# A change to a kernel

A Trainium2 kernel in Tile for eight cores. Each change is traced through the code before it is run; then its result is given, and at the end why.

## The inputs

From the reference program:

~~~python
kernel_name = 'mk_adj_resnorm_d4_adj_r2_50ebd6'
~~~

The reference program's inputs, by name, type and shape, before any split over the cores:

~~~text
x: bfloat16 [2048, 256]
adj: bfloat16 [2048, 2048]
L0_gnn_t: bfloat16 [1]
L0_gnn_weight: bfloat16 [256, 256]
L2_gnn_Wq: bfloat16 [256, 2048]
L2_gnn_Wk: bfloat16 [256, 2048]
L2_gnn_Wv: bfloat16 [256, 2048]
L2_gnn_Wout: bfloat16 [2048, 256]
L3_gnn_weight: bfloat16 [256, 256]
L3_gnn_bias: bfloat16 [256]
~~~

## The kernel

This version passes the check below. Parts that the changes do not touch are left out, as marked.

~~~python
import numpy as np
import ml_dtypes
import concourse.bass as bass
import concourse.tile as tile
from concourse import mybir
BF = mybir.dt.bfloat16
F32 = mybir.dt.float32
ALU = mybir.AluOpType
ACTF = mybir.ActivationFunctionType
GROUPS = [list(range(8))]
EPS = 1e-5
ORD = [(rh, 2 * c2 + cc_) for c2 in range(4) for rh in range(2) for cc_ in range(2)]
# ... lines 13 to 16 left out
def kernel(tc, ins, outs):
# ... lines 18 to 28 left out
    def dep(later, earlier):
        tc.add_manual_dep(later.ins, earlier.ins.name,
                          mybir.DependencyInfo(mybir.DependencyClass.Sync, mybir.DependencyReason.DATA),
                          reason="dma order")
    with tc.sbuf_pool(name="sb", bufs=1) as sb, tc.sbuf_pool(name="wk", bufs=3) as wk, \
            tc.psum_pool(name="ps", bufs=1) as ps:
        def T(shape, name, dt=BF, tag=None):
            return sb.tile(shape, dt, name=name, tag=tag or name)
        def bank(tag, dt=F32, bufs=1):
            return ps.tile([128, 512] if dt == F32 else [128, 1024], dt, name=f"bank_{tag}", tag=tag, bufs=bufs)
        pid = nc.sync.partition_id()
        ident = T([128, 128], "ident")
        adjR = [T([128, 2048], f"adjR{t}", tag="r3" + "ab"[t]) for t in range(2)]
        xs = T([128, 2, 8, 256], "xs", tag="r0")
        xo = T([128, 2, 256], "xo")
        W0 = T([128, 2, 256], "W0")
        W3 = T([128, 2, 256], "W3")
        tt = T([128, 1], "tt")
        Wq = T([128, 2, 2048], "Wq")
        Wk = T([128, 2, 2048], "Wk")
        Wv = T([128, 2, 2048], "Wv", tag="r4")
        Wo = T([128, 2, 256], "Wo")
        sel = T([128, 2, 4, 128], "sel")
# ... lines 52 to 80 stand in the diff
        ETg = [T([128, 8, 16, 64], f"ETg{q}") for q in range(4)]
        recvP = T([128, 8, 256], "recvP")
        recvA = T([128, 4, 256], "recvA")
        recvB = T([128, 4, 256], "recvB")
        x3s = T([128, 2, 256], "x3s")
        x3g = [T([128, w, 256], f"x3g{t}") for t, w in enumerate((8, 4, 4))]
        hs = T([128, 2, 256], "hs")
        cen = T([128, 2, 256], "cen")
        W3c = T([128, 2, 256], "W3c")
        epsb = T([128, 1], "epsb", F32)
        ys = T([128, 2, 256], "ys")
        yg = [T([128, 8, 256], f"yg{t}") for t in range(2)]
# ... lines 93 to 110 stand in the diff
        nc.gpsimd.memset(cen[:], -1.0 / 256.0)
        for k in range(2):
            blk = cen[:, k, k * 128:k * 128 + 128]
            nc.gpsimd.tensor_tensor(blk, blk, ident[:], ALU.add)
        ttf = T([128, 1], "ttf", F32)
        omt = T([128, 1], "omt", F32)
        def vec_copy(o, i):
            nc.vector.tensor_copy(o, i)
        def act_copy(o, i):
            nc.scalar.copy(o, i)
        def stats_a(v, lo=0, hi=128):
            st = wk.tile([128, 6], F32, name="ln_st")
            mv = wk.tile([128, 2], F32, name="ln_mv")
            rstd = wk.tile([128, 1], F32, name="ln_rstd")
            nc.vector.bn_stats(st[lo:hi], v)
            nc.vector.bn_aggr(mv[lo:hi], st[lo:hi])
            nc.vector.tensor_scalar(rstd[lo:hi], mv[lo:hi, 1:2], EPS, None, ALU.add)
            def fin():
                nc.gpsimd.tensor_tensor(rstd[lo:hi], rstd[lo:hi], mhalf[lo:hi, 0:1], ALU.pow)
                return mv[lo:hi, 0:1], rstd[lo:hi]
            return fin
        def stats_s(v, lo=0, hi=128, eps=None):
            st = wk.tile([128, 6], F32, name="ln_st")
            mv = wk.tile([128, 2], F32, name="ln_mv")
            rstd = wk.tile([128, 1], F32, name="ln_rstd")
            nc.vector.bn_stats(st[lo:hi], v)
            nc.vector.bn_aggr(mv[lo:hi], st[lo:hi])
            nc.scalar.activation(rstd[lo:hi], mv[lo:hi, 1:2], ACTF.Sqrt, bias=epsb[lo:hi] if eps is None else eps)
            def fin():
                nc.vector.reciprocal(rstd[lo:hi], rstd[lo:hi])
                return mv[lo:hi, 0:1], rstd[lo:hi]
            return fin
# ... lines 143 to 149 stand in the diff
                r = cc.remote_dma_broadcast_einops(dst, src, remote_sem=s, repeat=pat, **kw)
                cc.wait_inc(s, 16, acquire=[dst])
                return cc.last_trigger
            def exchange(dst, src):
                s = sem.pop(0)
                cc.remote_dma_broadcast_einops(dst, src, remote_sem=s, rearrange="R (S i) j d -> S (R i) j d")
                cc.wait_inc(s, 16, acquire=[dst])
            def exchange_rows(dst, srcs):
                s = sem.pop(0)
                for q, src in enumerate(srcs):
                    cc.remote_dma_broadcast_einops(dst[64 * q:64 * q + 64], src, remote_sem=s, rearrange="R (S i) j d -> S (i j) R d")
                cc.wait_inc(s, 16 * len(srcs), acquire=[dst])
            ET = mybir.EngineType
# ... lines 163 to 190 stand in the diff
                            nc.tensor.matmul(pz[2 * nt + dt][:, 0:128], lhsT=xs[:, rh, c, dt * 128:dt * 128 + 128],
                                             rhs=adjT[:, ORD.index((rh, c)), nt * 128:nt * 128 + 128],
                                             start=(rh == 0 and c == 0), stop=(rh == 1 and c == 7))
                def z_out(nt):
                    sl = slice(nt * 128, nt * 128 + 128)
                    for dt in range(2):
                        nc.vector.scalar_tensor_tensor(zT[:, dt, sl], pz[2 * nt + dt][:, 0:128], ttf[:], xoT[:, dt, sl], ALU.mult, ALU.add)
                def y_mm(nt):
                    py = bank("M") if nt == 0 else bank("O0")
                    nc.tensor.matmul(py[:, 0:256], lhsT=ident[:], rhs=xo[:, nt, :], start=True, stop=False)
                    for dt in range(2):
                        nc.tensor.matmul(py[:, 0:256], lhsT=zT[:, dt, nt * 128:nt * 128 + 128], rhs=W0[:, dt, :], start=False, stop=(dt == 1))
                    return py
                def exp_adj(q):
                    nc.scalar.activation(ETo[:, q], adjT[:, :, 64 * q:64 * q + 64], ACTF.Exp, scale=2.0, bias=esh[:])
                def mask_adj(q):
                    eq = wk.tile([128, 16, 64], BF, name="eq", bufs=1)
                    nc.vector.tensor_scalar(eq[:], adjT[:, :, 64 * q:64 * q + 64], 0.0, None, ALU.not_equal)
                    nc.vector.tensor_tensor(ETo[:, q], ETo[:, q], eq[:], ALU.mult)
                gat = []
# ... lines 211 to 226 stand in the diff
                            for dt in range(2):
                                o = cc_ * 512 + dpt * 256 + dt * 128
                                nc.tensor.transpose(pt[:, o:o + 128],
                                                    Wv[:, dt, c * 256 + dpt * 128:c * 256 + dpt * 128 + 128], ident[:])
                    ev(WvT[:, 2 * c2:2 * c2 + 2], pt[:].rearrange("p (c a b) -> p c a b", c=2, a=2))
# ... lines 232 to 238 stand in the diff
                        for dpt in range(2):
# ... lines 240 to 324 stand in the diff
                    lns.append((v, p1[nt], *[wk.tile([128, w], F32, name=nm) for w, nm in ((6, "ln_st"), (2, "ln_mv"), (1, "ln_rstd"))]))
                def l1_ops(nt):
                    v, p, st, mv, rstd = lns[nt]
                    nc.vector.reciprocal(rdeg[:, nt:nt + 1], p[:, 256:257])
                    yield
                    nc.vector.scalar_tensor_tensor(v[:], p[:, 0:256], rdeg[:, nt:nt + 1], x1s[:, nt, 0:256], ALU.mult, ALU.add)
                    yield
                    nc.vector.bn_stats(st[:], v[:])
                    yield
                    nc.vector.bn_aggr(mv[:], st[:])
                    yield
                    nc.vector.tensor_scalar(rstd[:], mv[:, 1:2], EPS, None, ALU.add)
                    nc.gpsimd.tensor_tensor(rstd[:], rstd[:], mhalf[:, 0:1], ALU.pow)
                    yield
                    norm(x2o[:, nt, :], v[:], mv[:, 0:1], rstd[:])
# ... lines 340 to 342 left out
                    next(g)
                x2p = []
                def x2_tr(nt):
                    pt = bank("A", BF, 3)
# ... lines 347 to 360 stand in the diff
                    for dt in range(2):
                        for k in range(2):
                            nc.tensor.matmul(pw[:, dt * 256:dt * 256 + 256], lhsT=cen[:, k, dt * 128:dt * 128 + 128],
                                             rhs=W3[:, k, :], start=(k == 0), stop=(k == 1))
                    return lambda: act_copy(W3c[:], pw[:].rearrange("p (a b) -> p a b", a=2))
                KT = [T([128, 8, 256], f"KT{t}", tag="r3" + "ab"[t]) for t in range(2)]
                QT = T([128, 2, 2048], "QT", tag="r2")
                Vp = [T([128, 8, 257], f"Vp{rh}", tag=f"rx{rh}") for rh in range(2)]
                for rh in range(2):
                    nc.gpsimd.memset(Vp[rh][:, :, 256:257], 1.0)
                def proj_t(W, dst, c2, dpt, ev):
                    pk = bank("A", F32, 3)
                    for cc_ in range(2):
                        c = 2 * c2 + cc_
                        for dt in range(2):
                            nc.tensor.matmul(pk[:, cc_ * 256:cc_ * 256 + 256],
                                             lhsT=W[:, dt, c * 256 + dpt * 128:c * 256 + dpt * 128 + 128],
                                             rhs=x2T[:, dt, :], start=(dt == 0), stop=(dt == 1))
# ... lines 379 to 411 stand in the diff
                x3o = T([128, 256], "x3o", F32)
                xb = T([128, 2, 256], "xb")
                x3T = T([128, 2, 128], "x3T")
                rd0 = T([128, 1], "rd0", F32)
# ... lines 416 to 423 left out
                def add_heads(pm, q):
                    rv = recvB if q == 3 else recvA
                    nc.tensor.matmul(pm[:, 0:256], lhsT=ident[:], rhs=x2o[:, 1, :], start=True, stop=False)
                    for j in range(4):
                        nc.tensor.matmul(pm[:, 0:256], lhsT=sel[:, q % 2, j, :], rhs=rv[:, j, :], start=False, stop=(j == 3))
                def add_heads_t(q, pts, ev):
                    b = q - 2
                    rv = recvB if b else recvA
                    rc = slice(64 * b, 64 * b + 64)
                    for dt in range(2):
                        dc = slice(dt * 128, dt * 128 + 128)
                        nc.tensor.matmul(pts[dt], lhsT=x2o[:, 1, dc], rhs=ident[:, rc], start=True, stop=False)
                        for j in range(4):
                            nc.tensor.matmul(pts[dt], lhsT=rv[:, j, dc], rhs=sel[:, b, j, rc], start=False, stop=(j == 3))
                    for dt in range(2):
                        ev(vT[b][:, dt, :], pts[dt])
                def residual(lo, hi, nt, v, m, r):
                    rs = wk.tile([128, 1], F32, name="rs")
                    nc.vector.tensor_tensor(rs[lo:hi], r, sdeg[lo:hi, nt:nt + 1], ALU.mult)
                    norm(x3o[lo:hi, :], v, m, rs[lo:hi])
                    nc.gpsimd.tensor_tensor(xb[lo:hi, nt, :], x3o[lo:hi, :], bs[lo:hi, nt, :], ALU.add)
                def x3_tr(nt, tag, hi=128):
                    pt = bank(tag, BF, 3 if tag == "A" else 1)
                    for dt in range(2):
                        nc.tensor.transpose(pt[:, dt * hi:dt * hi + hi], x3s[0:hi, nt, dt * 128:dt * 128 + 128], ident[0:hi, 0:hi])
                    act_copy(x3T[:, :, 0:hi], pt[:, 0:2 * hi].rearrange("p (a b) -> p a b", a=2))
                def times_w(aT, W, tag, lo=0, hi=128):
                    ph = bank(tag, F32, 3 if tag == "A" else 1)
                    for dt in range(2):
                        nc.tensor.matmul(ph[lo:hi, 0:256], lhsT=aT[:, dt, :], rhs=W[:, dt, :], start=(dt == 0), stop=(dt == 1))
                    return ph
                def send_h(piece):
                    if piece == 0:
                        gather(x3g[0][:], hs[:, 0, :], "R p d -> S p R d")
                    else:
                        gather(x3g[piece][:], hs[64 * piece - 64:64 * piece, 1, :], "R (k i) d -> S (R i) k d", sizes={"k": 4})
                def tail01():
                    add = nc.vector.tensor_tensor
                    add(hsum[:, 0:2], recvP[:, 0:2], recvP[:, 2:4], ALU.add)
                    yield
                    add(hsum[:, 2:4], recvP[:, 4:6], recvP[:, 6:8], ALU.add)
                    yield
                    add(hsum[:, 0:2], hsum[:, 0:2], hsum[:, 2:4], ALU.add)
                    add(hsum[:, 0], hsum[:, 0], x2o[:, 0, :], ALU.add)
                    yield
                    v = hsum[:, 0]
                    add(v, v, hsum[:, 1], ALU.add)
                    m, r = stats_a(v)()
                    yield
                    nc.vector.tensor_tensor(rd0[:], r, dis[:, 0:1], ALU.mult)
                    norm(x3s[:, 0, :], v, m, rd0[:])
                    yield
                    x3_tr(0, "A")
                    yield
                    act_copy(hs[:, 0, :], times_w(x3T, W3, "A")[:, 0:256])
                    send_h(0)
                    residual(0, 128, 0, v, m, r)
                def score(q, n, between=None):
                    rh, c = ORD[n]
                    S = bank("A", F32, 3)
                    for dpt in range(2):
                        nc.tensor.matmul(S[:], lhsT=KT[dpt][:, c, rh * 128:rh * 128 + 128],
                                         rhs=QT[:, dpt, q * 512:q * 512 + 512], start=(dpt == 0), stop=(dpt == 1))
                    ex = wk.tile([128, 512], BF, name="ex")
                    P = wk.tile([128, 512], BF, name="P", bufs=8)
                    nc.scalar.activation(ex[:], S[:], ACTF.Exp, scale=1.0 / 16.0)
                    if between:
                        between()
                    nc.vector.tensor_tensor(P[:].rearrange("p (r i) -> p r i", r=8), ex[:].rearrange("p (r i) -> p r i", r=8),
                                            ETg[q][:, :, n, :], ALU.mult)
                    return P
                fbS = fbA = fbT = PT = hsum = None
# ... lines 496 to 499 left out
                def range_check(qs):
                    w = 4 * len(qs)
                    r = rsum[:, qs[0]:qs[-1] + 1, :].rearrange("p q j -> p (q j)")
                    nc.vector.scalar_tensor_tensor(bad[:, 0:w], r, INV_LO, r, ALU.max, ALU.not_equal)
                    nc.vector.scalar_tensor_tensor(bad[:, w:2 * w], r, INV_HI, r, ALU.min, ALU.not_equal)
# ... lines 505 to 509 left out
                def pv1(q, n, P, j):
                    rh, c = ORD[n]
                    nc.tensor.matmul(Ob[q][j][:, 0:257], lhsT=P[:, j::4], rhs=Vp[rh][:, c, :], start=(n == 0), stop=(n == 15))
                def pv(q, n, P):
                    if n == 0:
                        Ob[q] = [bank(f"O{j}") for j in range(4)]
# ... lines 516 to 524 left out
                def normalise(q, j, dve=None):
                    o = partB[:, j, :] if q == 3 else partA[:, q, j, :]
                    rs = rsum[:, q, j:j + 1]
                    if j % 2 if dve is None else dve:
# ... lines 529 to 552 stand in the diff
                    mx = wk.tile([128, 1], F32, name="mx")
                    sm = wk.tile([128, 1], F32, name="sm")
                    nc.vector.tensor_reduce(mx[:], fbS[:], mybir.AxisListType.X, ALU.max)
                    nc.vector.tensor_scalar(mx[:], mx[:], -1.0, None, ALU.mult)
                    nc.scalar.activation(fbT[:], fbS[:], ACTF.Exp, bias=mx[:], accum_out=sm[:])
                    nc.vector.tensor_tensor(fbA[:, 1, :], fbT[:], fbA[:, 1, :], ALU.mult)
                    nc.vector.reciprocal(sm[:], sm[:])
                    for h in range(2):
                        pt = bank(tag, BF)
                        for k in range(8):
                            o = h * 1024 + k * 128
                            nc.tensor.transpose(pt[:, k * 128:k * 128 + 128], fbA[:, 1, o:o + 128], ident[:])
                        vec_copy(PT[:, 8 * h:8 * h + 8, :], pt[:].rearrange("p (k n) -> p k n", k=8))
                    O = bank(tag)
                    for k in range(16):
                        nc.tensor.matmul(O[:, 0:256], lhsT=PT[:, k, :], rhs=Vp[k % 2][:, k // 2, 0:256], start=(k == 0), stop=(k == 15))
                    o = partB[:, bass.ds(j, 1), :] if late else partA[:].rearrange("p q j d -> p (q j) d")[:, bass.ds(q * 4 + j, 1), :]
                    nc.vector.tensor_scalar(o, O[:, 0:256].rearrange("p (a d) -> p a d", a=1), sm[:], None, ALU.mult)
                def add_x3(jt):
                    nc.tensor.matmul(py[jt][:, 0:256], lhsT=ident[:], rhs=xb[:, jt, :], start=False, stop=(jt == 1))
# ... lines 573 to 579 stand in the diff
                    proj_t(Wk, KT, 0, dpt, act_copy if dpt else vec_copy)
                for dpt in range(2):
                    proj_q(0, dpt, act_copy if dpt else vec_copy)
                w3c_out()
                for rh in range(2):
                    proj_v(0, rh, act_copy if rh else vec_copy)
                bg = []
                def step():
# ... lines 588 to 590 left out
                            return
                        except StopIteration:
                            bg.pop(0)
                pend = []
# ... lines 595 to 601 stand in the diff
                    nc.gpsimd.tensor_tensor(dis[:], deg[:], mhalf[:], ALU.pow)
                    nc.gpsimd.tensor_tensor(sdeg[:], deg[:], phalf[:], ALU.pow)
                    nc.gpsimd.tensor_scalar(epsd[:], deg[:], EPS, None, ALU.mult)
                    for nt in range(2):
                        nc.gpsimd.tensor_scalar(bs[:, nt, :], biasb[:], sdeg[:, nt:nt + 1], None, ALU.mult)
                def branch_a():
                    nonlocal fbS, fbA, fbT, PT, hsum
                    fbS = T([128, 2048], "fbS", F32, tag="Wq")
                    fbA = T([128, 2, 2048], "fbA", tag="Wk")
# ... lines 611 to 619 stand in the diff
                for q in range(4):
                    for n in range(16):
                        if q == 0 and n in (3, 6, 9):
                            mask_adj(n // 3)
                            send_e(n // 3)
# ... lines 625 to 634 stand in the diff
                        if q == 0 and n == 10:
# ... lines 636 to 643 stand in the diff
                            late.append(nc.sync.dma_start(out=biasb[:], in_=ins["L3_gnn_bias"][None, :].to_broadcast([128, 256])))
                            for d in late:
                                dep(d, gat[-1])
                        if q == 0 and n == 15:
                            partA = T([128, 3, 4, 256], "partA", tag="r4")
                        if q < 3 and n in (12, 14):
                            proj_q(q + 1, (n - 12) // 2, vec_copy)
                        if q == 1 and n == 4:
                            csum = T([128, 256], "csum", F32)
                            nc.gpsimd.tensor_tensor(csum[:], adjC[:, 0, :], adjC[:, 1, :], ALU.add)
                            for kt in range(2, 16):
                                nc.gpsimd.tensor_tensor(csum[:], csum[:], adjC[:, kt, :], ALU.add)
                        pend.append((q, n, score(q, n, {(3, 3): check_a, (3, 5): branch_a}.get((q, n)))))
                        if q == 3 and n >= 14:
                            if n == 14:
                                step()
# ... lines 660 to 666 left out
                        if q == 3 and n == 7:
                            bg.append(tail01())
                        if n < 12:
                            step()
                while len(pend) > 1:
                    pv(*pend.pop(0))
                    step()
# ... lines 674 to 679 left out
                while bg:
                    step()
                pm2 = bank("M")
                add_heads(pm2, 2)
                range_check([3])
                py = [bank("A", F32, 3), bank("A", F32, 3)]
                pf = bank("A", F32, 3)
                count_bad(8, pf[0:1, 0:8])
                add_heads_t(2, [pm2[:, 256:320], pm2[:, 320:384]], act_copy)
                agg(0, 0, 0, 6)
                normalise(3, 1)
# ... lines 691 to 697 stand in the diff
                v2 = pm2[0:64, 0:256]
                m2, r2 = stats_a(v2, 0, 64)()
                h2 = times_w(vT[0], W3c, "A", 0, 64)
                nc.vector.tensor_scalar(hs[0:64, 1, :], h2[0:64, 0:256], r2, dis[0:64, 1:2], ALU.mult, ALU.mult)
                agg(0, 0, 6, 8)
                pm3 = bank("O2")
                add_heads(pm3, 3)
                v3 = pm3[64:128, 0:256]
                add_heads_t(3, [bank("O3")[:, 0:64], bank("O1")[:, 0:64]], act_copy)
                h3 = times_w(vT[1], W3c, "O0", 64, 128)
                fin3 = stats_s(v3, 64, 128)
                send_h(1)
                m3, r3 = fin3()
                nc.vector.tensor_scalar(hs[64:128, 1, :], h3[64:128, 0:256], r3, dis[64:128, 1:2], ALU.mult, ALU.mult)
                send_h(2)
                residual(0, 64, 1, v2, m2, r2)
                residual(64, 128, 1, v3, m3, r3)
                agg(1, 0)
                add_x3(0)
                for jt in range(2):
# ... lines 718 to 724 stand in the diff
                    norm(ys[:, jt, :], v, m, r)
                    gather(yg[jt][:], ys[:, jt, :], "R p d -> S p R d")
                    nc.sync.dma_start(out=ov[:, :, jt, :], in_=yg[jt][:])
~~~

## The check

Each version is built for the chip and then run in the instruction-level simulator with its race detector on. The run must end, and the outputs must be finite and agree with the reference within bounds. A version can fail by a data race, a semaphore race, a deadlock, NaN or inf, wrong values, a read of memory that it has not written, or a refusal by the build. The simulator fills memory that was never written with NaN and refuses most reads of bytes that still belong to an earlier tile. Tile gives a tile its slot at its first write; tiles of one tag take their slots in the order in which the code first writes them, while other ready work may be reordered; a deadlock over slots is found when the kernel is built.

## Change 1, to the kernel above

~~~diff
--- before.py
+++ after.py
@@ -52,29 +52,30 @@
         biasb = T([128, 256], "biasb")
         adj = ins["adj"]
         x = ins["x"]
-        xv = x[:, :].rearrange("(rh p c) d -> p rh c d", rh=2, c=8)
+        xv = x[:, :].rearrange("(p h c) d -> p h c d", h=2, c=8)
         nc.scalar.dma_start(out=ident[:], in_=ident_d[:, :])
         nc.scalar.dma_start(out=xs[:, 0, 0:4], in_=xv[:, 0, 0:4])
-        nc.scalar.dma_start(out=W0[:], in_=ins["L0_gnn_weight"][:, :].rearrange("(k p) e -> p k e", p=128))
-        nc.scalar.dma_start(out=tt[:], in_=ins["L0_gnn_t"][None, :].to_broadcast([128, 1]))
-        aown = adj[bass.ds(pid * 256, 256), :].rearrange("(t p) m -> t p m", t=2)
-        xown = x[bass.ds(pid * 256, 256), :].rearrange("(t p) m -> p t m", t=2)
+        nc.scalar.dma_start(out=xs[:, 0, 4:6], in_=xv[:, 0, 4:6])
+        aown = adj[bass.ds(pid * 256, 256), :].rearrange("(p t) m -> t p m", t=2)
+        xown = x[bass.ds(pid * 256, 256), :].rearrange("(p t) m -> p t m", t=2)
         for nt in range(2):
-            for h in range(2):
-                nc.sync.dma_start(out=adjR[nt][:, 1024 * h:1024 * h + 1024], in_=aown[nt][:, 1024 * h:1024 * h + 1024])
-        nc.sync.dma_start(out=xs[:, 0, 4:8], in_=xv[:, 0, 4:8])
+            nc.sync.dma_start(out=adjR[nt][:], in_=aown[nt])
+        nc.sync.dma_start(out=xs[:, 0, 6:8], in_=xv[:, 0, 6:8])
         nc.sync.dma_start(out=xs[:, 1], in_=xv[:, 1])
+        nc.sync.dma_start(out=tt[:], in_=ins["L0_gnn_t"][None, :].to_broadcast([128, 1]))
         nc.sync.dma_start(out=xo[:], in_=xown)
+        nc.sync.dma_start(out=W0[:], in_=ins["L0_gnn_weight"][:, :].rearrange("(k p) e -> p k e", p=128))
         nc.sync.dma_start(out=Wo[:], in_=ins["L2_gnn_Wout"][:, :].rearrange("(k p) e -> p k e", p=128))
         nc.sync.dma_start(out=Wv[:], in_=ins["L2_gnn_Wv"][:, :].rearrange("(k p) e -> p k e", p=128))
         wkv = ins["L2_gnn_Wk"][:, :].rearrange("(k p) e -> p k e", p=128)
         nc.sync.dma_start(out=Wk[:, :, 0:512], in_=wkv[:, :, 0:512])
-        wqv = ins["L2_gnn_Wq"][:, :].rearrange("(k p) e -> p k e", p=128)
-        nc.sync.dma_start(out=Wq[:, :, 0:1024], in_=wqv[:, :, 0:1024])
+        wqv = ins["L2_gnn_Wq"][:, :].rearrange("(k p) (v t e) -> t p k v e", p=128, v=4, t=2)
+        Wqv = Wq[:].rearrange("p k (v t e) -> p t k v e", v=4, t=2)
+        def load_wq(t):
+            return [nc.sync.dma_start(out=Wqv[:, t, k], in_=wqv[t][:, k]) for k in range(2)]
+        load_wq(0)
         nc.sync.dma_start(out=W3[:], in_=ins["L3_gnn_weight"][:, :].rearrange("(k p) e -> p k e", p=128))
-        late1 = [nc.sync.dma_start(out=Wq[:, :, 1024:2048], in_=wqv[:, :, 1024:2048]),
-                 nc.sync.dma_start(out=Wk[:, :, 512:2048], in_=wkv[:, :, 512:2048]),
-                 ]
+        late1 = [nc.sync.dma_start(out=Wk[:, :, 512:2048], in_=wkv[:, :, 512:2048])] + load_wq(1)
         x1s = T([128, 2, 258], "x1s")
         x1g = [T([128, 8, 258], f"x1g{t}", tag=f"rx{t}") for t in range(2)]
         ETo = T([128, 4, 16, 64], "ETo", tag="r5")
@@ -93,18 +94,20 @@
         wz = T([128, 512], "wz", tag="partB")
         nc.vector.memset(wz[:], 0.0)
         pw = bank("M")
-        for _ in range(9):
+        for _ in range(11):
             nc.tensor.matmul(pw[:], lhsT=wz[:, 0:128], rhs=wz[:], start=True, stop=True)
         mhalf = T([128, 2], "mhalf", F32)
         phalf = T([128, 2], "phalf", F32)
         esh = T([128, 1], "esh", F32)
         ones = T([128, 1], "ones")
         onesf = T([128, 1], "onesf", F32)
+        ones2 = T([128, 128], "ones2")
         nc.gpsimd.memset(mhalf[:], -0.5)
         nc.gpsimd.memset(phalf[:], 0.5)
         nc.gpsimd.memset(esh[:], ESHIFT)
         nc.gpsimd.memset(ones[:], 1.0)
         nc.gpsimd.memset(onesf[:], 1.0)
+        nc.gpsimd.memset(ones2[:], 1.0)
         nc.gpsimd.memset(x1s[:, :, 256:257], 1.0)
         nc.gpsimd.memset(x1s[:, :, 257:258], 0.0)
         nc.gpsimd.memset(epsb[:], EPS)
@@ -143,7 +146,7 @@
         def norm(o, v, m, r):
             return nc.vector.tensor_scalar(o, v, m, r, ALU.subtract, ALU.mult)
         shared = [g[:] for g in x1g] + [e[:] for e in ETg] + [recvP[:], recvA[:], recvB[:]] + [g[:] for g in x3g] + [g[:] for g in yg]
-        with tc.collective(replica_groups=GROUPS, shared_outs=shared, sems=15) as cc:
+        with tc.collective(replica_groups=GROUPS, shared_outs=shared, sems=17) as cc:
             sem = list(cc.sems)
             def gather(dst, src, pat, **kw):
                 s = sem.pop(0)
@@ -163,28 +166,43 @@
             with tc.manual_schedule(engines={ET.PE, ET.DVE, ET.Activation, ET.Pool}):
                 adjT = T([128, 16, 256], "adjT", tag="rA")
                 adjTv = adjT[:].rearrange("p (a r b) n -> p r a b n", a=4, r=2)
+                adjTi = adjT[:].rearrange("p (g e k t) n -> p t e g k n", g=2, e=2, k=2)
                 cnt = T([128, 2], "cnt", F32)
                 rcnt = T([128, 2], "rcnt", F32)
                 inc = T([128, 2, 2048], "inc", tag="r2")
+                sd = T([128, 2, 128], "sd", tag="x3T")
+                sB = T([128, 256], "sB", tag="ys")
                 xoT = T([128, 2, 256], "xoT", F32)
                 zT = T([128, 2, 256], "zT")
                 pz = [bank(f"O{i}") for i in range(4)]
                 def adj_tr(nt, rh, ev):
                     pt = bank("A", BF, 3)
                     for c in range(8):
-                        st = 1024 * rh + c
-                        nc.tensor.transpose(pt[:, c * 128:c * 128 + 128], adjR[nt][:, st: st + 1017: 8], ident[:])
+                        nc.tensor.transpose(pt[:, c * 128:c * 128 + 128], adjR[nt][:, 8 * rh + c::16], ident[:])
                     return lambda: ev(adjTv[:, rh, :, :, nt * 128:nt * 128 + 128], pt[:].rearrange("p (a b n) -> p a b n", a=4, b=2))
                 def count(nt):
                     nc.vector.tensor_scalar(inc[:, nt, :], adjR[nt][:, :], 0.0, 0.0, ALU.is_gt, ALU.add,
                                             accum_out=cnt[:, nt:nt + 1])
                     nc.vector.tensor_scalar(rcnt[:, nt:nt + 1], cnt[:, nt:nt + 1], 1e-24, None, ALU.max)
                     nc.gpsimd.tensor_tensor(rcnt[:, nt:nt + 1], rcnt[:, nt:nt + 1], mhalf[:, 0:1], ALU.pow)
-                def inc_mul(nt):
-                    nc.vector.tensor_scalar(inc[:, nt, :], inc[:, nt, :], rcnt[:, nt:nt + 1], None, ALU.mult)
-                def inc_add(eng, nt, lo, hi):
-                    sl = slice(512 * lo, 512 * hi)
-                    eng.tensor_tensor(inc[:, nt, sl], inc[:, nt, sl], adjR[nt][:, sl], ALU.add)
+                def scale_b(pb):
+                    for nt in range(2):
+                        nc.vector.tensor_scalar(sd[:, nt, :], ident[:], rcnt[:, nt:nt + 1], None, ALU.mult)
+                    nc.tensor.matmul(pb, lhsT=ones2[:], rhs=sd[:].rearrange("p t n -> p (t n)"), start=True, stop=True)
+                    nc.vector.tensor_copy(sB[:], pb)
+                def inc_mask(t):
+                    nc.vector.tensor_scalar(incT[t][:].rearrange("p (g e k) n -> p (g e k) n", g=2, e=2),
+                                            adjT[:, t::2, :], 0.0, None, ALU.is_gt)
+                def inc_half(t, e):
+                    return incT[t][:].rearrange("p (g e k) n -> p e g k n", g=2, e=2)[:, e]
+                def inc_mul(eng, t, e):
+                    for g in range(2):
+                        o = inc_half(t, e)[:, g]
+                        eng.tensor_tensor(o, o, sB[:, None, :].to_broadcast([128, 2, 256]), ALU.mult)
+                def inc_add(eng, t, e):
+                    o = inc_half(t, e)
+                    for g in range(2):
+                        eng.tensor_tensor(o[:, g], o[:, g], adjTi[:, t, e, g], ALU.add)
                 def l0(nt, rh, c0=0, c1=8):
                     for c in range(c0, c1):
                         for dt in range(2):
@@ -211,16 +229,9 @@
                 def send_e(q):
                     for lo, hi in ([(0, 4), (4, 16)] if q == 0 else [(0, 16)]):
                         gat.append(gather(ETg[q][:, :, lo:hi, :], ETo[:, q, lo:hi, :], "R p k i -> S p R k i"))
-                incT = None
-                def inc_tr(nt, h, ev):
-                    pt = bank("A", BF, 3)
-                    for kk in range(8):
-                        kt = h * 8 + kk
-                        nc.tensor.transpose(pt[:, kk * 128:kk * 128 + 128], inc[:, nt, kt * 128:kt * 128 + 128], ident[:])
-                    ev(incT[nt][:, h * 8:h * 8 + 8, :], pt[:].rearrange("p (k n) -> p k n", k=8))
                 WvT = None
                 def wvt(c2, ev):
-                    pt = bank("A", BF, 3) if c2 < 2 else bank("M", BF)
+                    pt = bank("A", BF, 3) if c2 < 3 else bank("M", BF)
                     for cc_ in range(2):
                         c = 2 * c2 + cc_
                         for dpt in range(2):
@@ -232,7 +243,7 @@
                 def wvo_at(dt, c2):
                     if c2 < 2:
                         return Wvo[:, dt, c2]
-                    return Wv[:, dt, 1024:1536].rearrange("p (c e) -> p c e", c=2)
+                    return Wv[:, dt, 512 * c2:512 * c2 + 512].rearrange("p (c e) -> p c e", c=2)
                 def wvo(c2, dt, pw, ev):
                     for cc_ in range(2):
                         c = 2 * c2 + cc_
@@ -240,85 +251,88 @@
                             nc.tensor.matmul(pw[:, cc_ * 256:cc_ * 256 + 256], lhsT=WvT[:, c, dpt, dt * 128:dt * 128 + 128],
                                              rhs=Wo[:, dpt, :], start=(dpt == 0), stop=(dpt == 1))
                     ev(wvo_at(dt, c2), pw[:].rearrange("p (c e) -> p c e", c=2))
+                def send_x1(t):
+                    for e in range(2):
+                        gather(x1g[t][:, 4 * e:4 * e + 4, :], x1s[e::2, t, :], "R (i k) d -> S (R i) k d", sizes={"k": 4})
                 e0 = adj_tr(0, 0, act_copy)
                 e1 = adj_tr(0, 1, vec_copy)
                 e0()
                 count(0)
                 e1()
+                l0(0, 0, 0, 4)
                 e2 = adj_tr(1, 0, act_copy)
-                l0(0, 0, 0, 4)
                 e2()
-                nc.vector.tensor_copy(ttf[:], tt[:])
-                nc.vector.tensor_scalar(omt[:], ttf[:], -1.0, 1.0, ALU.mult, ALU.add)
-                e3 = adj_tr(1, 1, vec_copy)
+                e3 = adj_tr(1, 1, act_copy)
+                e3()
                 count(1)
-                inc_mul(0)
-                e3()
-                inc_mul(1)
-                inc_add(nc.gpsimd, 0, 0, 2)
-                inc_add(nc.gpsimd, 1, 3, 4)
                 l0(0, 0, 4, 8)
                 l0(1, 0)
+                incT = [T([128, 8, 256], f"incT{h}", tag="r3" + "ab"[h]) for h in range(2)]
+                inc_mask(0)
                 pt = bank("M", BF)
                 for dt in range(2):
                     for nt in range(2):
                         nc.tensor.transpose(pt[:, dt * 256 + nt * 128: dt * 256 + nt * 128 + 128],
                                             xo[:, nt, dt * 128:dt * 128 + 128], ident[:])
+                pb = bank("A", F32, 3)
+                scale_b(pb[:, 0:256])
+                nc.vector.tensor_copy(ttf[:], tt[:])
+                nc.vector.tensor_scalar(omt[:], ttf[:], -1.0, 1.0, ALU.mult, ALU.add)
                 nc.scalar.activation(xoT[:], pt[:, 0:512].rearrange("p (a b) -> p a b", a=2), ACTF.Copy, scale=omt[:])
+                inc_mul(nc.vector, 0, 0)
+                inc_add(nc.gpsimd, 0, 0)
                 l0(0, 1)
                 z_out(0)
                 exp_adj(0)
                 exp_adj(1)
-                inc_add(nc.vector, 0, 2, 4)
                 l0(1, 1, 0, 5)
                 y0 = y_mm(0)
                 l0(1, 1, 5, 8)
-                incT = [T([128, 16, 128], "incT0", tag="r3a"), None]
-                inc_tr(0, 0, act_copy)
+                inc_mul(nc.vector, 0, 1)
                 fin0 = stats_a(y0[:, 0:256])
                 z_out(1)
-                inc_add(nc.vector, 1, 2, 3)
                 m0, r0 = fin0()
                 ln0 = norm(x1s[:, 0, 0:256], y0[:, 0:256], m0, r0)
-                gather(x1g[0][:], x1s[:, 0, :], "R p f -> S p R f")
-                inc_tr(0, 1, act_copy)
+                send_x1(0)
+                WvT = T([128, 8, 2, 256], "WvT", tag="r0")
+                wvt(0, act_copy)
                 y1 = y_mm(1)
+                inc_add(nc.vector, 0, 1)
                 fin1 = stats_a(y1[:, 0:256])
-                WvT = T([128, 8, 2, 256], "WvT", tag="r0")
-                VT = WvT[:, 6:8]
-                wvt(0, act_copy)
-                inc_add(nc.vector, 1, 0, 2)
+                wvt(1, act_copy)
+                inc_mask(1)
                 m1, r1 = fin1()
                 ln1 = norm(x1s[:, 1, 0:256], y1[:, 0:256], m1, r1)
-                gather(x1g[1][:], x1s[:, 1, :], "R p f -> S p R f")
+                send_x1(1)
                 for d in late1:
                     dep(d, ln1)
-                wv1 = []
-                wvt(1, lambda o, i: wv1.append((o, i)))
-                wvt(2, lambda o, i: wv1.append((o, i)))
-                incT[1] = T([128, 16, 128], "incT1", tag="r3b")
-                inc_tr(1, 1, act_copy)
-                inc_tr(1, 0, vec_copy)
-                vec_copy(*wv1[0])
-                vec_copy(*wv1[1])
+                wvt(2, act_copy)
+                wvt(3, act_copy)
+                for e in range(2):
+                    inc_mul(nc.vector, 1, e)
+                    inc_add(nc.vector, 1, e)
+                Wvo = T([128, 2, 2, 2, 256], "Wvo")
+                for dt in range(2):
+                    wvo(0, dt, bank(("O3", "O0")[dt]), act_copy)
                 exp_adj(2)
                 exp_adj(3)
                 mask_adj(0)
                 send_e(0)
                 x2o = T([128, 2, 256], "x2o")
                 x2T = T([128, 2, 256], "x2T")
-                x2Tq = T([128, 2, 256], "x2Tq")
                 rdeg = T([128, 2], "rdeg", F32)
                 p1 = [bank(f"O{1 + nt}") for nt in range(2)]
-                for kn in range(2):
-                    for nt in range(2):
-                        for R in range(8):
-                            nc.tensor.matmul(p1[nt][:, 0:257], lhsT=incT[nt][:, 2 * R + kn, :],
-                                             rhs=x1g[kn][:, R, 0:257], start=(kn == 0 and R == 0), stop=(kn == 1 and R == 7))
-                Wvo = T([128, 2, 2, 2, 256], "Wvo")
-                for c2 in range(2):
-                    for dt in range(2):
-                        wvo(c2, dt, bank(("O3", "M", "O0", "O3")[2 * c2 + dt]), act_copy)
+                for t in range(2):
+                    for e in range(2):
+                        for nt in range(2):
+                            for k in range(4):
+                                nc.tensor.matmul(p1[nt][:, 0:257], lhsT=inc_half(t, e)[:, k % 2, k // 2, nt * 128:nt * 128 + 128],
+                                                 rhs=x1g[t][:, 4 * e + k, 0:257], start=(t + e + k == 0), stop=(t + e + k == 5))
+                nb = 0
+                for c2 in range(1, 3):
+                    for dt in range(2):
+                        wvo(c2, dt, bank(("O3", "M", "O0")[nb % 3]), act_copy)
+                        nb += 1
                 lns = []
                 for nt in range(2):
                     v = wk.tile([128, 256], F32, name="v")
@@ -347,14 +361,12 @@
                     for dt in range(2):
                         nc.tensor.transpose(pt[:, dt * 128:dt * 128 + 128], x2o[:, nt, dt * 128:dt * 128 + 128], ident[:])
                     vec_copy(x2T[:, :, nt * 128:nt * 128 + 128], pt[:, 0:256].rearrange("p (a b) -> p a b", a=2))
-                    for dt in range(2):
-                        act_copy(x2Tq[:, dt, :].rearrange("p (q r i) -> p r q i", q=4, r=8)[:, 4 * nt:4 * nt + 4],
-                                 pt[:, dt * 128:dt * 128 + 128].rearrange("p (r q i) -> p r q i", q=4, r=4))
                 x2_tr(0)
-                w20 = []
-                wvo(2, 0, bank("M"), lambda o, i: w20.append((o, i)))
+                w30 = []
+                wvo(3, 0, bank("M"), lambda o, i: w30.append((o, i)))
                 x2_tr(1)
-                act_copy(*w20[0])
+                act_copy(*w30[0])
+                wvo(3, 1, bank("O3"), act_copy)
                 adjC = None
                 def center_w_mm():
                     pw = bank("O0")
@@ -379,33 +391,19 @@
                     ev(dst[dpt][:, 2 * c2:2 * c2 + 2, :], pk[:].rearrange("p (c r) -> p c r", c=2))
                 def proj_q(q, dpt, ev):
                     pk = bank("A", F32, 3)
-                    for c in range(8):
+                    for v in range(4):
+                        c = 2 * v + q // 2
                         for dt in range(2):
-                            nc.tensor.matmul(pk[:, c * 64:c * 64 + 64],
+                            nc.tensor.matmul(pk[:, v * 128:v * 128 + 128],
                                              lhsT=Wq[:, dt, c * 256 + dpt * 128:c * 256 + dpt * 128 + 128],
-                                             rhs=x2Tq[:, dt, q * 64:q * 64 + 64], start=(dt == 0), stop=(dt == 1))
-                    ev(QT[:, dpt, q * 512:q * 512 + 512].rearrange("p (x c) -> p c x", c=8),
-                       pk[:].rearrange("p (c x) -> p c x", c=8))
-                def proj_vt(c2, dpt, ev):
-                    pk = bank("M")
-                    for cc_ in range(2):
-                        c = 2 * c2 + cc_
-                        for dt in range(2):
-                            nc.tensor.matmul(pk[:, cc_ * 256:cc_ * 256 + 256],
-                                             lhsT=Wv[:, dt, c * 256 + dpt * 128:c * 256 + dpt * 128 + 128],
-                                             rhs=x2T[:, dt, :], start=(dt == 0), stop=(dt == 1))
-                    ev(VT[:, :, dpt, :], pk[:].rearrange("p (c r) -> p c r", c=2))
+                                             rhs=x2T[:, dt, :].rearrange("p (t r h u) -> p h t r u", t=2, r=8, h=2)[:, q % 2],
+                                             start=(dt == 0), stop=(dt == 1))
+                    ev(QT[:, dpt, q * 512:q * 512 + 512].rearrange("p (x t v) -> p v t x", t=2, v=4),
+                       pk[:].rearrange("p (v t x) -> p v t x", v=4, t=2))
                 def proj_v(c2, rh, ev):
                     pk = bank("A", F32, 3)
-                    if c2 < 3:
-                        for dt in range(2):
-                            nc.tensor.matmul(pk[:], lhsT=x2T[:, dt, rh * 128:rh * 128 + 128],
-                                             rhs=wvo_at(dt, c2), start=(dt == 0), stop=(dt == 1))
-                    else:
-                        for cc_ in range(2):
-                            for dpt in range(2):
-                                nc.tensor.matmul(pk[:, cc_ * 256:cc_ * 256 + 256], lhsT=VT[:, cc_, dpt, rh * 128:rh * 128 + 128],
-                                                 rhs=Wo[:, dpt, :], start=(dpt == 0), stop=(dpt == 1))
+                    for dt in range(2):
+                        nc.tensor.matmul(pk[:], lhsT=x2T[:, dt, rh * 128:rh * 128 + 128], rhs=wvo_at(dt, c2), start=(dt == 0), stop=(dt == 1))
                     ev(Vp[rh][:, 2 * c2:2 * c2 + 2, 0:256], pk[:].rearrange("p (c e) -> p c e", c=2))
                 partA = None
                 partB = T([128, 4, 256], "partB")
@@ -529,24 +527,24 @@
                         nc.vector.tensor_scalar(o, Ob[q][j][:, 0:256], rs, None, ALU.mult)
                     else:
                         nc.scalar.activation(o, Ob[q][j][:, 0:256], ACTF.Copy, scale=rs)
-                def softmax_with_max(q, j, late):
+                def softmax_with_max(q, row, j, late):
                     for r in range(8):
-                        nc.sync.dma_start(out=fbA[16 * r:16 * r + 16, 0, :], in_=adj[bass.ds(q * 64 + j + 256 * r, 16, step=4), :])
+                        nc.sync.dma_start(out=fbA[16 * r:16 * r + 16, 0, :], in_=adj[bass.ds(row + 2 * j + 256 * r, 16, step=8), :])
                     qx = wk.tile([128, 2, 128], BF, name="qx", bufs=1)
                     tag = "O1" if late else "M"
-                    tag = "O1" if late else "M"
                     nc.vector.tensor_copy(qx[:], QT[:, :, bass.ds(q * 512 + j, 128, step=4)])
-                    aV = fbA[:, 0, :].rearrange("p (w c) -> p c w", c=8)
-                    mv = fbA[:, 1, :].rearrange("p (c w) -> p c w", c=8)
-                    sv = fbS[:].rearrange("p (c w) -> p c w", c=8)
+                    aV = fbA[:, 0, :].rearrange("p (w h c) -> p c h w", h=2, c=8)
+                    mv = fbA[:, 1, :].rearrange("p (c h w) -> p c h w", c=8, h=2)
+                    sv = fbS[:].rearrange("p (c h w) -> p c h w", c=8, h=2)
                     for b in range(4):
                         S = bank(tag)
                         for dpt in range(2):
                             nc.tensor.matmul(S[:], lhsT=qx[:, dpt, :], rhs=KT[dpt][:, 2 * b:2 * b + 2, :],
                                              start=(dpt == 0), stop=(dpt == 1))
                         nc.scalar.activation(fbS[:, b * 512:b * 512 + 512], S[:], ACTF.Copy, scale=1.0 / 16.0)
-                    nc.vector.scalar_tensor_tensor(sv, aV, 2.0, sv, ALU.mult, ALU.add)
-                    nc.vector.tensor_scalar(mv, aV, 0.0, None, ALU.not_equal)
+                    for h in range(2):
+                        nc.vector.scalar_tensor_tensor(sv[:, :, h], aV[:, :, h], 2.0, sv[:, :, h], ALU.mult, ALU.add)
+                        nc.vector.tensor_scalar(mv[:, :, h], aV[:, :, h], 0.0, None, ALU.not_equal)
                     nc.vector.tensor_tensor(fbS[:], fbS[:], fbA[:, 1, :], ALU.mult)
                     nc.vector.tensor_scalar(fbT[:], fbA[:, 1, :], -1.0, 1e6, ALU.add, ALU.mult)
                     nc.vector.tensor_tensor(fbS[:], fbS[:], fbT[:], ALU.add)
@@ -573,7 +571,7 @@
                 def agg(jt, piece, lo=0, hi=8):
                     s0, w = ((0, 8), (8, 4), (12, 4))[piece]
                     for k in range(lo, min(w, hi)):
-                        nc.tensor.matmul(py[jt][:, 0:256], lhsT=adjC[:, s0 + k, jt * 128:jt * 128 + 128], rhs=x3g[piece][:, k, :],
+                        nc.tensor.matmul(py[jt][:, 0:256], lhsT=adjC[:, s0 + k, jt::2], rhs=x3g[piece][:, k, :],
                                          start=(piece == 0 and k == 0), stop=(jt == 0 and piece == 2 and k == w - 1))
                 w3c_out = center_w_mm()
                 for dpt in range(2):
@@ -595,7 +593,7 @@
                 def check_a():
                     pd = bank("M")
                     for jt in range(2):
-                        nc.tensor.matmul(pd[:, jt:jt + 1], lhsT=csum[:, jt * 128:jt * 128 + 128], rhs=onesf[:], start=True, stop=True)
+                        nc.tensor.matmul(pd[:, jt:jt + 1], lhsT=csum[:, jt::2], rhs=onesf[:], start=True, stop=True)
                     count_bad(24, pd[0:1, 4:28])
                     nc.vector.tensor_reduce(flag[0:1, 0:1], pd[0:1, 4:28], mybir.AxisListType.X, ALU.max)
                     vec_copy(deg[:], pd[:, 0:2])
@@ -611,9 +609,11 @@
                     fbT = T([128, 2048], "fbT", F32, tag="r0")
                     PT = T([128, 16, 128], "PT", tag="r5")
                     with tc.If(unsafe(0) != 0):
-                        with tc.For_i(0, 3, 1) as fq:
+                        with tc.For_i(0, 2, 1) as fq:
                             with tc.For_i(0, 4, 1) as fj:
-                                softmax_with_max(fq, fj, False)
+                                softmax_with_max(fq, fq * 128, fj, False)
+                        with tc.For_i(0, 4, 1) as fj:
+                            softmax_with_max(2, 1, fj, False)
                     exchange_rows(recvP[:], [partA[:, q] for q in range(2)])
                     exchange(recvA[:], partA[:, 2])
                     hsum = T([128, 4, 256], "hsum", F32, tag="ETg0")
@@ -625,10 +625,6 @@
                         if q == 0 and n in (2, 5, 9):
                             for dpt in range(2):
                                 proj_t(Wk, KT, {2: 1, 5: 2, 9: 3}[n], dpt, act_copy if dpt else vec_copy)
-                        if q == 0 and n == 4:
-                            wvo(2, 1, bank("M"), vec_copy)
-                        if q == 0 and n in (7, 8):
-                            proj_vt(3, n - 7, act_copy if n % 2 else vec_copy)
                         if q == 0 and n in (3, 6, 10):
                             for rh in range(2):
                                 proj_v({3: 1, 6: 2, 10: 3}[n], rh, act_copy if rh else vec_copy)
@@ -636,8 +632,8 @@
                             adjC = T([128, 16, 256], "adjC", tag="rA")
                             late = []
                             acol = adj[:, bass.ds(pid * 256, 256)]
-                            late.append(nc.sync.dma_start(out=adjC[:, 0:8, :], in_=acol.rearrange("(r t p) j -> t p r j", t=2, p=128)[0]))
-                            ahi = acol.rearrange("(r t s i) j -> r t i s j", r=8, t=2, s=8)
+                            late.append(nc.sync.dma_start(out=adjC[:, 0:8, :], in_=acol.rearrange("(r p t) j -> t p r j", t=2, p=128)[0]))
+                            ahi = acol.rearrange("(r s i t) j -> r t i s j", r=8, t=2, s=8)
                             for r in range(8):
                                 late.append(nc.sync.dma_start(out=adjC[16 * r:16 * r + 16, 8:16, :], in_=ahi[r, 1]))
                             late.append(nc.sync.dma_start(out=sel[:], in_=sel_d[:, :].rearrange("p (b j m) -> p b j m", b=2, j=4)))
@@ -691,7 +687,7 @@
                 nc.vector.tensor_reduce(flag[0:1, 1:2], pf[0:1, 0:8], mybir.AxisListType.X, ALU.max)
                 with tc.If(unsafe(1) != 0):
                     with tc.For_i(0, 4, 1) as fj:
-                        softmax_with_max(3, fj, True)
+                        softmax_with_max(3, 129, fj, True)
                 exchange(recvB[:], partB[:])
                 junk = T([128, 1], "junk", F32)
                 nc.scalar.activation(junk[:], epsb[:], ACTF.Sqrt)
@@ -718,7 +714,7 @@
                     agg(jt, 1)
                     agg(jt, 2)
                 add_x3(1)
-                ov = out[:, :].rearrange("(r t p) d -> p r t d", t=2, p=128)
+                ov = out[:, :].rearrange("(r p t) d -> p r t d", t=2, p=128)
                 for jt in range(2):
                     v = py[jt][:, 0:256]
                     m, r = stats_s(v, eps=epsd[:, jt:jt + 1])()
~~~

### Trace

1. Hunks in order.
 - Loads: `xv` becomes (p h c), `aown`/`xown` become (p t), `Wq` is loaded by head parity, and W0 and tt move to the sync queue.
 - Setup: 11 warm-up matmuls, and a new `ones2`.
 - Collective: `sems` goes from 15 to 17.
 - Helpers: `adjTi`, `sd` (tag x3T), `sB` (tag ys), `scale_b`, `inc_mask`, `inc_half`, and a strided `adj_tr`.
 - `inc_tr` is removed; `wvt` and `wvo_at` are extended to c2=3.
 - Layer order is rewritten: `send_x1`, incT as [128,8,256] in r3a/r3b, and the p1 loops.
 - `x2Tq`, `proj_vt` and `VT` are removed; `proj_q` and `proj_v` are rewritten.
 - The fallback gains a `row` argument, and its loops are split.
 - `agg`, `check_a`, the adjC loads and `ov` are re-indexed.

2. Node layout. `xs[p,h,c]` holds node 16p+8h+c. `adjR[nt][:, 8 * rh + c::16]` takes columns 16p+8rh+c, 128 of them. The evacuation view (a r b) puts c=2a+b at slot 4a+2r+b, which is `ORD.index((rh,c))`. Own rows are 2p+t, so adjT column nt*128+p is local row 2p+nt, and xo uses the same rule. Layer 0 agrees.

3. Does incT match the rows that `send_x1` delivers? `adjT[:, t::2, :]` gives index s'=4g+2e+k at slot 8g+4e+2k+t, so a=2g+e, r=k, and the node is 16P+8k+4g+2e+t. `adjTi` splits slots as (g e k t), the same number. `x1s[e::2, t, :]` with (i k), k=4, sends partition 2(4i+k)+e, local row 16i+4k+2e+t, to partition 16R+i, slot 4e+k: node 16P+4k+2e+t. The matmul uses `[:, k % 2, k // 2` with slot 4e+k, so 4k equals 8(k//2)+4(k%2). First trip: t=e=k=0, start. Middle: t=1,e=0,k=2, g=0, k'=1, node 16P+9 on both sides. Last: sum 5, stop, reached only at (1,1,3). Each nt has its own bank, O1 or O2. Correct.

4. Scale. `sd[:, nt]` is ident times rcnt, a diagonal. The matmul with `ones2` puts rcnt[nt][n] on every partition at column nt*128+n, which is adjT's column rule. The result is mask*rcnt+adj, transposed, as before. `ones2` is memset, `rcnt` comes from `count`, and `sB` is copied from PSUM by VectorE before its first `inc_mul`. GpSimd's `inc_add` touches only SBUF. `sB[:, None, :].to_broadcast` is a zero-step middle dimension on a source, which no printed builder line rules on.

5. Is any tag reused too early? incT[0] takes r3a after the reads of adjR[0] by `adj_tr(0,*)` and `count(0)`, all written above it. incT[1] takes r3b after `e3` and `count(1)`. KT follows the p1 matmuls in the code. `sd` (512 B) precedes x3T of equal size; `sB` (512 B) precedes ys (1 KiB). Although `ys` is declared first, its first write comes much later, and the slot goes by first write. `inc` is now written only by `count`, then QT takes r2. Growth is ones2 at 256 B against x2Tq's removed 1 KiB, so no sum is needed.

6. PSUM and engine order. Could the fixed order close a cycle?
 - A tiles: e0, e1, e2, e3, pb, wvt 0 to 2, each evacuated by an instruction that waits on nothing later.
 - M tiles: warm-up, xo transpose (freed by xoT on ScalarE), y0 (freed by ln0), wvt(3), wvo(1,1), then wvo(3,0).
 - ScalarE's xoT waits on `omt` on VectorE, which is behind the sB copy, which waits on the pb matmul, which stands before `l0(0, 1)`. No edge returns.
 - GpSimd performs `inc_add(0,0)` after VectorE's mul, then the pow of `fin0`. That pow needs y0, whose zT is written before it on VectorE.
 - O0 holds pz[0], y1, wvo(0,1), wvo(2,0), then the centre matmul. O3 holds pz[3], wvo(0,0), wvo(1,0), wvo(2,1), wvo(3,1). Each earlier reader is earlier in the code.
 The suspicion closes.

7. Wv in place. `wvo_at` for c2=3 writes Wv columns 1536:2048. All four `wvt` calls that read Wv come before the first such write, and `proj_vt`, the other reader, is gone. WvT in r0 follows the last `l0` read of xs and is read by wvo(3,1) long before fbT. partA takes r4 after proj_v(3) at n=10.

8. Semaphores. Gathers now are x1 4, E 2+1+1+1=5, exchange_rows 1, exchange 2, h 3, y 2: 17 pops for 17. Each has its own semaphore with a wait of 16, or 32 for the two row sends. The two x1 halves write disjoint slots 0:4 and 4:8.

9. Attention order. A query in ETg[q] at (R,i) is row 256R+128(q%2)+2i+q//2. With i=4w+v, chunk c=2v+q//2 and local row 32R+16(q%2)+w, so p=16R+8(q%2)+w//2 and t=w%2. The rhs view (t r h u), h=q%2, gives exactly that, and the QT column 8(8R+u)+4t+v equals 64R+4w+v. Trip q=0, v=0: c=0. q=3, v=3: c=7. Key KT[c][rh*128+p] is local row 2p+rh, position 16p+8rh+c, agreeing with adjT; Vp has the same order. Parity-0 Wq is loaded by `load_wq(0)` and serves q 0 and 1; `load_wq(1)` writes the rest, and Tile orders its reads for q 2 and 3.

10. Fallback. Rows are row+2j+256r+8w, with row 0,128,1,129 for q 0..3, matching step 9. The largest is 129+6+1792+120=2047, in bounds. The view (w h c) matches the keys, and Vp[k%2][k//2] matches the (c h w) chunks. The per-h split keeps three dimensions per operand.

11. Output side. adjC slots 0:8 hold nodes 256r+2p, matching hs[:,0]. `ahi` gives 256r+2(16s+i)+1, matching piece slots where p=16k+i or 64+16k+i. `jt::2` on adjC and csum selects output row 2p+jt, and `ov` writes 256r+2p+t. dis, deg and bs follow the same order.

12. The x1 send has a source with partition step 2 and k inside i. The Trainium skill (DMA: Bandwidth & Descriptors) warns that a DMA's SBUF pattern with a non-leading dimension stepping partitions mis-addresses. The lowering of `remote_dma_broadcast_einops` is not printed. The (S i) j d and (k i) patterns already ask it to regroup partitions, but step 2 is new. This remains an open risk, not a finding.

13. Forecast: every permutation, tag, bank and semaphore count closes. The riskiest new access is `x1s[e::2, t, :]` into `x1g[t][:, 4 * e:4 * e + 4, :]`; its indices close with `inc_half(t, e)[:, k % 2, k // 2`, and only the builder's handling of the strided source is unseen. A refusal there, or at `sB[:, None, :]`, is the main alternative. A pass is expected.

Verdict before the run: it passes the check (chance of passing: 80 in 100).

### Result

The version passed the check.

## Why change 1 passed

A near version was refused by the build:

~~~text
ValueError: Not enough space for pool "wk" with 17.0625 kb per partition, max_allocated=0 in MemoryType.SB. There was 17.03125 kb per partition left
Pool allocated at kernel.py:43
~~~

From that version to this one:

~~~diff
--- before.py
+++ after.py
@@ -171,6 +171,6 @@
                 rcnt = T([128, 2], "rcnt", F32)
                 inc = T([128, 2, 2048], "inc", tag="r2")
-                sd = T([128, 2, 128], "sd")
-                sB = T([128, 256], "sB")
+                sd = T([128, 2, 128], "sd", tag="x3T")
+                sB = T([128, 256], "sB", tag="ys")
                 xoT = T([128, 2, 256], "xoT", F32)
                 zT = T([128, 2, 256], "zT")
~~~

The closest limit was SBUF space. The near version's message says `wk` needs 17.0625 KiB per partition and 17.03125 KiB is left: 32 bytes short. Its only difference is that `sd` and `sB` lack `tag="x3T"` and `tag="ys"`. Each holds 256 bf16 values per partition, 512 B, so separate slots cost 1,024 B.

With the tags, neither slot grows: `x3T` is 512 B and `ys` is 1,024 B. By derivation 18.03125 KiB is left, 992 B spare. The change otherwise adds `ones2` (256 B) and removes `x2Tq` (1,024 B), a net 768 B down. With separate slots the net is 256 B up, and the message shows that does not fit.

Sharing is safe because the lifetimes are far apart. `sd` is last read by the `ones2` matmul in `scale_b`, and `sB` by `inc_mul(nc.vector, 1, e)`. `x3T` is first written in `x3_tr`, called from `tail01`, which is queued at `q == 3 and n == 7` and runs in later steps, and `ys` in the last `norm`. Slots go by first write, a rule the check states, so the early declaration of `ys` does no harm. The fit itself is the message's rule.

The trace in hindsight. The forecast was right. Step 5 decided the space and tag question: it sized `sd`, `sB`, `x3T` and `ys` correctly and weighed 256 B against 1 KiB, a net fall of 768 B. It closed with "no sum is needed" and did not see that separate slots for the two new tiles would miss by 32 bytes; step 13 named the `x1s[e::2, t, :]` send as riskiest instead. Steps 3 and 8 recount correctly: node 16P+9 in the middle trip, and 17 pops for 17 semaphores. Steps 4 and 12 left open whether the builder takes `sB[:, None, :].to_broadcast` and the strided send; the pass settles both for build and simulator, while the chip was not run.

To carry over. When a change adds small scratch tiles to a nearly full SBUF, compare the net bytes with separate slots against shared tags, and check that each borrowed tag's later tile is first written after the scratch tile's last read.
